# A change to a kernel

A Trainium2 kernel in raw Bass. Each change is traced through the code before it is run; then its result is given, and at the end why.

## The inputs

From the reference program:

~~~python
kernel_name = 'mk_flamingo_gated_d1_seqx_r4_f23f47'
~~~

The reference program's inputs, by name, type and shape:

~~~text
x: float32 [32, 112, 256]
ctx_1024: float32 [32, 375, 256]
g_xattn: float32 [1]
g_ffn: float32 [1]
L0_xattn_Wq: float32 [256, 256]
L0_xattn_bq: float32 [256]
L0_xattn_Wk: float32 [256, 256]
L0_xattn_bk: float32 [256]
L0_xattn_Wv: float32 [256, 256]
L0_xattn_bv: float32 [256]
L0_xattn_Wo: float32 [256, 256]
L0_xattn_bo: float32 [256]
L0_ffn_r1_w: float32 [128, 262]
L0_ffn_r1_b: float32 [128]
L0_ffn_r2_w: float32 [32, 128]
L0_ffn_w_up: float32 [32, 1024, 256]
L0_ffn_w_down: float32 [32, 256, 512]
L0_ffn_a_up: float32 [16, 256, 256]
L0_ffn_a_down: float32 [16, 256, 128]
~~~

## The kernel

This version passes the check below. Parts that the changes do not touch are left out, as marked.

~~~python
from contextlib import ExitStack
import numpy as np
import concourse.bass as bass
from concourse import mybir
F32 = mybir.dt.float32
BF16 = mybir.dt.bfloat16
I32 = mybir.dt.int32
ALU = mybir.AluOpType
ACT = mybir.ActivationFunctionType
X = mybir.AxisListType.X
NB, T, C = 32, 112, 256
NH, DH = 16, 16
WINDOW = 128
assert T <= WINDOW
GB = 4
NG = NB // GB
NT = GB * T
HU = 4
NU = NH // HU
GU = GB * NU
# ... lines 21 to 26 stand in the diff
ROW = C + NE
FIND = 8
FINDS = -(-CAP // FIND)
PAD = FIND * FINDS
HALF = PAD // 2
WAKE = 8
assert HALF % FIND == 0 and HC <= HALF
NCH, CHB = 4, NB // 4
GROUP_OF = (4, 4, 8, 16)
LISTS = len(GROUP_OF)
FIRST_OF = [sum(GROUP_OF[:g]) for g in range(LISTS + 1)]
assert FIRST_OF[LISTS] == NE
LCH = [128 // n for n in GROUP_OF]
LT = [NB // n * T for n in LCH]
LIST_BANKS = (3, 6, 7, 2)
LAST_ROUNDS = {11: (0,), 12: (1,), 13: (2, 3)}
RANKS, FOUND_AHEAD = 4, 5
LIST_PARTS = RANKS + FINDS + 1
LIST_STEPS = {
    1: [(e, k) for e in (0, 1) for k in (2, 2, 3, 3, 4, 4, 4)],
    2: [(1, 4), (2, 4), (2, 4), (3, 2), (3, 3)] + [(3, 4)] * 4 + [(e, k) for e in (4, 5) for k in (2, 3, 3, 4, 4, 4, 4)],
    3: [(6, 4), (7, 4), (8, 4), (8, 4)] + [(e, k) for e in range(9, 13) for k in (2, 3, 4, 4, 4)]}
BASES_IN, PLACED_IN = {2: 2, 7: 3}, {2: 1, 6: 2, 14: 3}
LISTED = 16
STARTED = {1: RANKS + FOUND_AHEAD, 2: 0, 3: 0}
LIST_AT = [(at, g, STARTED[g] + n) for g, steps in LIST_STEPS.items() for n, at in enumerate(steps)]
assert all(STARTED[g] + len(steps) >= LIST_PARTS for g, steps in LIST_STEPS.items())
# ... lines 54 to 59 left out
ABOVE, NOWHERE = float(2 << DBITS), float(3 << DBITS - 1)
KE = INTER // 128
KD = KE + 1
WE_COLS = 2 * 2 * INTER + KE * C
WA_COLS = 2 * 2 * AINTER + C
SCALE = 0.05
TAB = {}
_at = 0
for _name, _n in (("ident", 128), ("cos", T), ("sin", T), ("causal", T), ("parity", 2),
                  ("rev", NE), ("chunk", 128), ("seek", PAD), ("spare", 2), ("share", 1)):
    TAB[_name] = slice(_at, _at + _n)
    _at += _n
TAB_COLS = _at
TAB_FIRST = TAB["parity"].stop
def table():
    t = np.zeros((128, TAB_COLS), np.float32)
    t[:, TAB["ident"]] = np.eye(128)
    half = DH // 2
    freq = (1.0 / 10000.0 ** (np.arange(half, dtype=np.float32) / half)).astype(np.float32)
    ang = np.arange(T, dtype=np.float32)[None, :] * freq[:, None]
    row = np.arange(128)
    t[:, TAB["cos"]] = np.cos(ang)[row % half]
    t[:, TAB["sin"]] = np.sin(ang)[row % half] * np.where(row % DH < half, -1.0, 1.0)[:, None]
    q = np.arange(T)
    t[:T, TAB["causal"]] = np.where(q[None, :] > q[:, None], -1e30, 0.0)
    t[:, TAB["rev"]] = 1 - np.arange(NE) / NE
# ... lines 86 to 92 stand in the diff
BOUND_COLS = (CANDS + 1) * ROUNDS + CANDS + 1
SRT_COLS = BOUND_COLS + 4 * ROUNDS
def search_table():
    t = np.zeros((128, SRT_COLS), np.float32)
    for r, step in enumerate(STEPS_OF):
        t[:, r * (CANDS + 1):r * (CANDS + 1) + CANDS] = -step
        t[:, BOUND_COLS + 4 * r:BOUND_COLS + 4 * r + 4] = [0.5 - 3 * step, 0.5 - 2 * step, step - 0.5, 2 * step - 0.5]
    return t
LAYOUTS = sorted(set(GROUP_OF))
LAY, LAY_COLS = {}, 0
for _n in LAYOUTS:
    LAY[_n] = (slice(LAY_COLS, LAY_COLS + _n), slice(LAY_COLS + _n, LAY_COLS + _n + 1))
    LAY_COLS += _n + 1
PARTS_OF = [n // NCH for n in LCH]
REGROUP = sum(PARTS_OF)
WAY = {"regroup": [sum(PARTS_OF[:g]) for g in range(LISTS)], "spread": REGROUP,
       "chunk": {n: REGROUP + LISTS + 2 * i for i, n in enumerate(LAYOUTS)},
       "before": {n: REGROUP + LISTS + 2 * i + 1 for i, n in enumerate(LAYOUTS)}}
WAYS = REGROUP + LISTS + 2 * len(LAYOUTS)
def lists_table():
    t = np.zeros((128, LAY_COLS), np.float32)
    row = np.arange(128)
    for n in LAYOUTS:
        t[:, LAY[n][0]] = (row[:, None] % n) == np.arange(n)[None, :]
        t[:, LAY[n][1]] = (row // n * (NB // (128 // n) * T) - TOKENS)[:, None]
    return t
def ways_table():
    t = np.zeros((128, WAYS, 128), np.float16)
    row = np.arange(128)
    for g, n in enumerate(GROUP_OF):
        chunk, expert = row // n, FIRST_OF[g] + row % n
        for h in range(PARTS_OF[g]):
            t[:, WAY["regroup"][g] + h] = (row[:, None] == chunk // PARTS_OF[g] * NE + expert) & (chunk % PARTS_OF[g] == h)
        t[:, WAY["spread"] + g] = row[:, None] == expert
    for n in LAYOUTS:
        t[:, WAY["chunk"][n]] = row[:, None] % n == row[None, :] % n
        t[:, WAY["before"][n]] = t[:, WAY["chunk"][n]] * (row[:, None] // n < row[None, :] // n)
# ... lines 130 to 135 left out
        self.sem = sem
    def __call__(self, eng):
        eng.sem_inc(self.sem, 1)
class Chain:
    def __init__(self, eng, sem):
        self.eng, self.sem, self.base, self.n = eng, sem, 0, 0
# ... lines 142 to 150 left out
    def leave(self, trips):
        assert self.n == self.per_trip, (self.sem, self.n, self.per_trip)
# ... lines 153 to 173 left out
EARLY_ROWS = (slice(0, 16), slice(16, 24), slice(24, 28))
# ... lines 175 to 179 left out
HIDDEN_ROWS, HIDDEN_BANK = 11, 1
TABLES = 13
SETUP = 2
def at_step(s, lag, front, own, prev):
    found = []
    for kind, items in enumerate(KINDS):
        items = FRONT_FIRST if kind == 0 and not own else items
        for n, (when, what, j) in enumerate(items):
            when += lag
            if kind == 0:
                assert when < STEPS
# ... lines 191 to 199 left out
BS, BO, BM = (0, 1, 2, 3), 4, (5, 6, 7)
BANKS_FIRST = {("K", 0): BM[0], ("K", 1): BM[1], ("V", 0): BM[2], ("X", 0): BS[2], ("X", 1): BS[3],
# ... lines 202 to 212 left out
def program(nc, d, ctx):
    def sb(name, shape, dt=F32):
        return ctx.enter_context(nc.sbuf_tensor(name, shape, dt))
    def sem(name):
        return ctx.enter_context(nc.semaphore(name))
    tab = sb("tab", [128, TAB_COLS])
    ident = tab[:, TAB["ident"]]
    wts = sb("wts", [T, NB, NE])
    hpre = sb("hpre", [HID, TOKENS])
    we = [[sb(f"we{s}{j}", [128, WE_COLS]) for j in range(2)] for s in range(2)]
# ... lines 223 to 225 left out
    r2t = sb("r2t", [HID, NE])
# ... lines 227 to 229 left out
    needed, same, half = sb("needed", [128, CANDS + 1], F16)[:], sb("same", [128, 128], F16)[:], sb("half", [128, 128], F16)[:]
# ... lines 231 to 235 left out
    banks += [ctx.enter_context(nc.psum_tensor(f"bank{i}", [128, 512], F32)) for i in range(4, 8)]
    ARENA = 25440
    arena = sb("arena", [128, ARENA])
    used = [0]
    def take(parts, shape, dt=F32):
        n = int(np.prod(shape))
        words = n if dt in (F32, I32) else (n + 1) // 2
        a = arena[:, used[0]:used[0] + words]
        used[0] += words
        assert used[0] <= ARENA, used[0]
        a = a if dt == F32 else a.bitcast(dt)
        names = "abcd"[:len(shape)]
        if len(shape) > 1:
            a = a.rearrange(f"p ({' '.join(names)}) -> p {' '.join(names)}", **dict(zip(names, shape)))
        return a[0:parts]
    wq, wk, wv = (take(128, [2, C]) for _ in range(3))
    ctxt = [take(128, [2, NT]) for _ in range(2)]
    xin = take(T, [GB, C])
    xn = take(T, [GB, C])
    xnt = take(128, [2, NT])
    proj = [take(128, [NT]) for _ in range(2)]
    prot = [take(128, [NT]) for _ in range(2)]
    assert NG % 2 == 0
    qt = [take(128, [2, NT])]
    kt = [take(128, [2, NT])]
    free_early = used[0]
    qt.append(take(128, [2, NT]))
    kt.append(take(128, [2, NT]))
# ... lines 264 to 270 stand in the diff
    mv1, mv2, mv3 = (take(T, [GB, 2]) for _ in range(3))
    rs1, rs2, tmp4 = (take(T, [GB]) for _ in range(3))
    bns = take(T, [GB, 6])
    kz = [take(128, [2, 2, T]) for _ in range(2)]
    vx = [take(T, [GB * NH // 2, 4, DH]) for _ in range(2)]
    nmx = [take(T, [2, HU]) for _ in range(2)]
    pr = [take(T, [HU, T]) for _ in range(2)]
    prt = [take(T, [HU, T]) for _ in range(4)]
    den = [take(T, [NH]) for _ in range(2)]
    rden, rdenx = take(T, [NH]), take(T, [C])
# ... lines 281 to 289 stand in the diff
    used[0] = 0
    prb, w0, w1 = (take(T, [NB, NE]) for _ in range(3))
    top8, key8 = (take(T, [NB, 8]) for _ in range(2))
    sc = take(T, [CHB, NCH, NE])
    sc_flat = sc.rearrange("p j c e -> p (j c e)")
    col = [take(T, [NB]) for _ in range(4)]
    assert used[0] <= free_early
    se = take(128, [CHB * T])
    digit_bits = [take(128, [CHB * T], I32) for _ in range(DIGITS)]
    digit = [take(128, [CHB * T], F16) for _ in range(DIGITS)]
    live = [digit[0]] + [take(128, [CHB * T], F16) for _ in range(DIGITS - 1)]
    over = take(128, [CHB * T], F16)
    junk = [take(128, [CHB * T], F16) for _ in range(CANDS)]
    reached, scalar_cand = take(128, [CANDS + 1]), take(128, [2])
    cnt = take(128, [4], F16)
    found = take(128, [DIGITS])
    lay = take(128, [LAY_COLS])
    ways = take(128, [WAYS, 128], F16)
    bound, low = take(128, [2], F16), [take(128, [1]) for _ in range(2)]
    bound_of = take(128, [LISTS, 2])
    kept = [None] + [take(128, [LT[g]], F16) for g in range(1, LISTS)]
    ranks = [take(128, [max(LT)], BF16) for _ in range(4)]
    bases = take(128, [LISTS, 2])
    at = [take(128, [PAD], I32).bitcast(mybir.dt.uint32) for _ in range(LISTS)]
    row_id = [take(128, [PAD]) for _ in range(LISTS)]
    ones = take(128, [T])
    used[0] = 0
    xr = [take(HC, [2, ROW]) for _ in range(4)]
    xet = [take(128, [2, CAP]) for _ in range(2)]
    th = [take(128, [CAP]) for _ in range(2)]
    gs = [take(128, [CAP]) for _ in range(2)]
    hh = [take(128, [KD, CAP]) for _ in range(2)]
    yt = [take(128, [2, CAP]) for _ in range(2)]
    yr = [take(HC, [2, C]) for _ in range(2)]
    fill = hpre[0:HC, 0:2 * ROW].rearrange("p (s c) -> p s c", s=2)
    zero = hpre[0:HC, 0:2 * C].rearrange("p (s c) -> p s c", s=2)
# ... lines 326 to 331 stand in the diff
    s_xin = sem("x_in")
    s_ctx = [sem("ctx_in0"), sem("ctx_in1")]
    s_mv1, s_rs1, s_xn, s_xnt = sem("mean1"), sem("rstd1"), sem("xn_ready"), sem("xnt_ready")
    s_xb = sem("bias_added")
    s_m = [sem("front_written"), sem("out_written"), sem("route_written")]
    s_mf = [sem("front_read"), sem("out_read"), sem("route_read")]
    s_proj, s_rot, s_rope, s_kz, s_v = (sem(n) for n in ("proj_ready", "rotated", "roped", "kz_ready", "v_ready"))
    s_s, s_mx, s_exp, s_ptr = sem("scores_ready"), sem("max_ready"), sem("exp_ready"), sem("probs_turned")
    s_pte = [sem("prt_even"), sem("prt_odd")]
    s_pv, s_rden, s_rdx, s_rt, s_rdent, s_att, s_x1 = (sem(n) for n in (
        "pv_done", "rden_ready", "rden_spread", "rden_turned", "rden_kept", "att_ready", "x1_ready"))
    s_ln2, s_rs2, s_mv3, s_st, s_xout, s_xfc = (sem(n) for n in (
        "ln2_stats", "rstd2", "xf_stats", "stats_ready", "x1_stored", "xf_kept"))
    s_mean, s_size, s_zc = sem("xf_mean"), sem("xf_sizes"), sem("zeros_counted")
    s_xft, s_ln2a = sem("xft_ready"), sem("xf_ready")
    s_dve, s_pool = sem("vector_chain"), sem("pool_chain")
    x_rows = d["x"].rearrange("(n p) c -> p n c", p=T)
    o_rows = d["out"][0:TOKENS, :].rearrange("(n p) c -> p n c", p=T)
    t_rows = d["rows"][0:TOKENS, :].rearrange("(n p) c -> p n c", p=T)
    block = ctx.enter_context(nc.Block())
    plain = Plain(sem("waits_carried"))
    GV = {}
    for s, per in ((s_mv1, 1), (s_rs1, 1), (s_xn, 1), (s_xb, 1), (s_xnt, 2), (s_proj, 4), (s_rot, 4),
                   (s_rope, 4), (s_kz, GB), (s_v, 2), (s_s, GU), (s_mx, GU // 2), (s_exp, GU), (s_ptr, GU),
                   (s_pte[0], GU // 2), (s_pte[1], GU // 2), (s_pv, GU // 2), (s_att, GB),
                   (s_rden, GB), (s_rdx, GB), (s_rt, GB), (s_rdent, GB), (s_x1, GB), (s_ln2, 1), (s_ln2a, 1), (s_mean, 1), (s_size, 1), (s_zc, 1), (s_rs2, 1), (s_mv3, 1), (s_st, 1),
                   (s_xft, 3), (s_xout, 16), (s_xfc, 16)):
# ... lines 359 to 381 left out
    def keep_warm(times, weights, data, bank=BS[0]):
        for _ in range(times):
            nc.tensor.matmul(banks[bank][0:T, 0:NT], weights, data, start=True, stop=True)
# ... lines 385 to 390 left out
    def load_expert(e, j):
        for i in range(PIECES):
            cols = slice(i * PIECE, (i + 1) * PIECE)
            nc.sync.dma_start(we[j // 2][j % 2][:, cols], d["w_experts"][e][:, cols]).then_inc(w_sem[j], 16)
# ... lines 395 to 412 left out
    assert EARLY_ROWS[-1].stop == EARLY
    LATE = slice(EARLY, NB)
    def bound_at(r):
        at = r * (CANDS + 1) + CANDS
        return srt[:, at:at + 1]
    def ahead(r, first, n):
        at = BOUND_COLS + 4 * r + first
        return srt[:, at:at + n]
    def routing_scalar(act):
        def shifted_exp(rows, count):
            act.wait_ge(s_sub, count)
            nc.scalar.activation(w0[:, rows, :], w0[:, rows, :], ACT.Exp).then_inc(s_e, 1)
# ... lines 425 to 441 left out
    def logits(pe, rows, bank, start=0):
        for b in range(rows.start, rows.stop):
            pe.wait_ge(s_mf[2], FIRST[2] + len(ROUTE) * (b // GB + 1))
            at = start + (b - rows.start) * NE
# ... lines 446 to 448 left out
    def routing_tensor(pe):
        logits(pe, LATE, BS[0])
        for j in range(CHB):
            if j % GB == 0:
                pe.wait_ge(s_scr, j // GB + 1)
            last = nc.tensor.transpose(banks[2 + j // GB][:, (j % GB) * T:(j % GB + 1) * T],
                                       sc_flat[:, j * 128:(j + 1) * 128], ident[0:T, 0:T])
# ... lines 456 to 481 left out
        for h in range(2):
            if h == 1:
                pe.wait_ge(s_wake, 1)
                keep_warm(3, ident[0:T, 0:T], tab[0:T, 0:NT])
# ... lines 486 to 495 left out
        nc.tensor.matmul(out, ways[:, WAY["before"][n], :], counts[:, g, 1:3], start=True, stop=False)
# ... lines 497 to 499 left out
    def shift_logits(dve, link, rows, bank, count, start=0):
        n = rows.stop - rows.start
        dve.wait_ge(s_lg, count)
        lg = banks[bank][0:T, start:start + n * NE].rearrange("p (b e) -> p b e", e=NE)
        link(nc.vector.tensor_reduce(col[0][:, rows], lg, X, ALU.max))
        link(nc.vector.tensor_tensor(w0[:, rows, :], lg, over_e(col[0][:, rows]), ALU.subtract))
        dve.sem_inc(s_sub, 1)
    def choose(dve, link, rows, part, count):
        n = rows.stop - rows.start
        c = [a[:, rows] for a in col]
        p, u, v = (a[:, rows, :] for a in (prb, w0, w1))
        second = lambda a: over_e(a[:, rows, 1])
# ... lines 512 to 517 left out
        elif part in (2, 6):
            values, out = (prb, top8) if part == 2 else (w0, key8)
            for b in range(rows.start, rows.stop):
# ... lines 521 to 524 left out
        elif part == 4:
            link(nc.vector.scalar_tensor_tensor(u, v, 0.0, over_b(tab[0:T, TAB["rev"]], n), ALU.is_ge, ALU.mult))
# ... lines 527 to 530 left out
        elif part == 8:
            for b in range(rows.start, rows.stop, min(n, CHB)):
                at = slice(b, b + min(n, CHB))
# ... lines 534 to 537 left out
    def token_weights(link, part):
# ... lines 539 to 544 left out
        else:
            chunk = part - 3
            at = slice(chunk * CHB, (chunk + 1) * CHB)
            nc.vector.tensor_tensor(wts[:, at, :], sc[:, :, chunk, :], over_e(col[3][:, at]), ALU.mult).then_inc(s_wts, 1)
    def search_setup(link):
# ... lines 550 to 552 left out
        nc.vector.tensor_copy(same, tab[:, TAB["chunk"]])
        nc.vector.tensor_scalar(half, tab[:, TAB["chunk"]], 0.5, None, ALU.mult)
        for g in range(LISTS):
            nc.vector.tensor_copy(place[g][:, LT[g]:], tab[:, TAB["seek"]])
        link(nc.vector.tensor_scalar(shift, tab[:, TAB["seek"]], -1.0, None, ALU.add))
    def routing_vector(dve, link):
# ... lines 559 to 563 left out
        def take_digit(k, h):
            half_of = slice(h * GB * T, (h + 1) * GB * T)
# ... lines 566 to 568 left out
        def to_float(k, h):
            half_of = slice(h * GB * T, (h + 1) * GB * T)
# ... lines 571 to 626 left out
        for i in range(FINDS):
            last = find(0, i)
            if (i + 1) * FIND == HALF:
                link(last)
                list_rows(dve, link, 0, slice(0, HALF))
# ... lines 632 to 637 left out
        list_rows(dve, link, 0, slice(HALF, PAD))
# ... lines 639 to 642 left out
    def list_part(dve, link, g, part, digits=None, sums=None):
# ... lines 644 to 666 left out
        elif part == RANKS + FINDS:
            list_rows(dve, link, g, slice(0, PAD))
# ... lines 669 to 671 left out
    def list_rows(dve, link, g, some):
        row = row_id[g][:, some]
        link(nc.vector.scalar_tensor_tensor(row, at[g][:, some], lay[:, LAY[GROUP_OF[g]][1]], shift[:, some], ALU.add, ALU.subtract))
        link(nc.vector.scalar_tensor_tensor(row, at[g][:, some], float(LT[g]), row, ALU.is_lt, ALU.mult))
        dve.sem_inc(s_found, 1)
    def list_slots(dve, g, h, rows):
        dve.wait_ge(s_placed, h + 1 if g == 0 else 2 * g + 2)
        return nc.vector.tensor_scalar(slot_row[:, h, FIRST_OF[g]:FIRST_OF[g + 1]], rows, tab[0:HC, TAB["spare"]][:, h:h + 1], None,
# ... lines 680 to 692 left out
    def experts_pool(pool):
# ... lines 694 to 696 left out
        def fetch(e, h):
            nc.gpsimd.indirect_dma_start(xr[e % 4][:, h, :], None, d["rows"], bass.IndirectOffsetOnAxis(
                ap=slot_row[:, h, e:e + 1], axis=0)).then_inc(s_xr[e % 4], 16)
        def add(e):
# ... lines 701 to 704 left out
            for h in range(2):
                if e == NE - 1 and h == 1:
                    pool.wait_ge(s_yr, NE + 1)
                nc.gpsimd.indirect_dma_start(d["out"], bass.IndirectOffsetOnAxis(
                    ap=slot_row[:, h, e:e + 1], axis=0), yr[e % 2][:, h, :], None,
# ... lines 710 to 724 left out
    def experts_scalar(act):
# ... lines 726 to 728 left out
        def expert(e, j, last):
            for k in range(KD):
# ... lines 731 to 733 left out
                nc.scalar.activation(th[m % 2], banks[m % 4][:, 0:CAP], ACT.Tanh, scale=0.5).then_inc(s_th, 1)
# ... lines 735 to 747 left out
    def experts_vector(dve, link):
        def turned(e, j, halves=False):
            dve.wait_ge(s_yw, e + 1)
            wait(dve, s_added, 32 * (e - 1))
            for h in range(2):
                last = nc.vector.tensor_scalar(yr[j % 2][:, h, :], banks[7][0:HC, h * C:(h + 1) * C],
                                               xr[j][:, h, bass.ds(C + e, 1)], None, ALU.mult)
                if halves or h == 1:
# ... lines 756 to 787 left out
    def experts_tensor(pe):
        def turn_rows(e, j, loads):
            pe.wait_ge(s_xr[j], 32 * loads)
            wait(pe, s_xet, e)
            for c in range(2):
                for h in range(2):
                    last = nc.tensor.transpose(banks[4][:, c * CAP + h * HC:c * CAP + (h + 1) * HC],
                                               xr[j][:, h, c * 128:(c + 1) * 128], ident[0:HC, 0:HC])
            last.then_inc(s_xrt, 1)
        def up(e, j, k):
            n, m = KD * e + k, KD * j + k
            wait(pe, s_hh, n - 3)
            w, width, at = (we[j // 2][j % 2], INTER, k * 128) if k < KE else (wa[j // 2], AINTER, 0)
# ... lines 801 to 806 left out
        def down(e, j, k):
# ... lines 808 to 810 left out
            w, col0 = (we[j // 2][j % 2], 4 * INTER + k * C) if k < KE else (wa[j // 2], 4 * AINTER)
# ... lines 812 to 816 left out
        def turn_back(e, j):
# ... lines 818 to 821 left out
            for h in range(2):
                for o in range(2):
                    last = nc.tensor.transpose(banks[7][0:HC, h * C + o * 128:h * C + (o + 1) * 128],
                                               yt[j % 2][:, o, h * HC:(h + 1) * HC], ident)
# ... lines 826 to 857 left out
        keep_warm(1, ident[0:T, 0:T], tab[0:T, 0:NT])
        list_bases(pe, 1, banks[7][:, 0:2])
        keep_warm(3, ident[0:T, 0:T], tab[0:T, 0:NT])
# ... lines 861 to 868 left out
    def _(sp):
# ... lines 870 to 873 left out
        for dst, name in ((wo, "wo"), (r1t, "r1t"), (r1s, "r1s"), (r1b, "r1b"), (r2t[:], "r2t")):
            nc.sync.dma_start(dst, d[name]).then_inc(s_const, 16)
        def fill_slots():
            sp.wait_ge(s_filled, 1)
            nc.sync.dma_start(d["rows"][TOKENS:TOKENS + CAP, :].rearrange("(s p) c -> p s c", p=HC),
# ... lines 879 to 881 left out
        def group(g, par, front, own, prev, _=1):
# ... lines 883 to 889 left out
                plain(sp)
                wait(sp, s_xb, g + 1)
                plain(sp)
                nc.sync.dma_start(xin, x_rows[:, bass.ds(GB * (g + 1), GB), :]).then_inc(s_xin, 16)
                if not prev:
                    fill_slots()
                    load_pair(0, 0)
                    nc.sync.dma_start(srt, d["search"]).then_inc(s_dig, 16)
            if prev:
                wait(sp, s_x1, GB * g)
                plain(sp)
                nc.sync.dma_start(o_rows[:, bass.ds(GB * (g - 1), GB), :], x1[1 - par]).then_inc(s_xout, 16)
            if prev:
                wait(sp, s_ln2a, g)
                plain(sp)
                nc.sync.dma_start(t_rows[:, bass.ds(GB * (g - 1), GB), 0:C], xf).then_inc(s_xfc, 16)
        sp.sem_inc(s_xfc, 1)
        groups(nc.sync.Fori, group)
        attention_done(sp)
        nc.sync.dma_start(lay, d["lists"]).then_inc(s_lay, 16)
        nc.sync.dma_start(ways, d["ways"]).then_inc(s_lay, 16)
        load_pair(1, 1)
        sp.wait_ge(s_wts, NCH)
        nc.sync.dma_start(t_rows[:, :, C:C + NE], wts[:]).then_inc(s_wout, 16)
        experts_sync(sp)
    @block.gpsimd
# ... lines 916 to 921 stand in the diff
            wait(pool, s_mv1, n + 1)
            plain(pool)
            link(nc.gpsimd.tensor_scalar(tmp4, mv1[:, :, 1], 1e-5, None, ALU.add))
            signal(pool, nc.gpsimd.tensor_tensor(rs1, tmp4, half_pow[:, 0:4], ALU.pow), s_rs1, n + 1)
        def add_bias(n, par):
            wait(pool, s_xin, 16 * (n + 1))
            pool.wait_ge(s_gate, 3)
            wait(pool, s_ln2a, n - 1)
            wait(pool, s_xout, 16 * (n - 1))
            for b in range(GB):
                last = nc.gpsimd.tensor_tensor(x1[par][:, b, :], xin[:, b, :], gbo, ALU.add)
            signal(pool, last, s_xb, n + 1)
        def rope(n, par, z):
            wait(pool, s_rot, 4 * n + z + 1)
            link(nc.gpsimd.tensor_tensor(prot[z % 2].rearrange("p (b t) -> p b t", b=GB),
                                         prot[z % 2].rearrange("p (b t) -> p b t", b=GB),
                                         tab[:, TAB["sin"]].unsqueeze(1).to_broadcast([128, GB, T]), ALU.mult))
            if z < 2:
                wait(pool, s_kz, GB * (n - 1))
                dst = kt[par][:, z, :]
            else:
                wait(pool, s_s, GU * (n - 1))
                dst = qt[par][:, z - 2, :]
            signal(pool, nc.gpsimd.tensor_tensor(dst, pcos[z % 2], prot[z % 2], ALU.add), s_rope, 4 * n + z + 1)
        def spread(n, par, b):
            if b == 0:
                wait(pool, s_rope, 4 * n + 2)
            wait(pool, s_s, GU * n + NU * (b - 1))
            signal(pool, nc.gpsimd.tensor_tensor(
                kz[b % 2], kt[par][:, :, b * T:(b + 1) * T].unsqueeze(2).to_broadcast([128, 2, 2, T]),
                tab[:, TAB["parity"]].unsqueeze(1).unsqueeze(3).to_broadcast([128, 2, 2, T]),
                ALU.mult), s_kz, GB * n + b + 1)
        def ln2_rstd(r):
            wait(pool, s_ln2, r + 1)
            plain(pool)
            link(nc.gpsimd.tensor_scalar(tmp4, mv2[:, :, 1], 1e-5, None, ALU.add))
            signal(pool, nc.gpsimd.tensor_tensor(rs2, tmp4, half_pow[:, 0:4], ALU.pow), s_rs2, r + 1)
        def router_stats(r):
# ... lines 960 to 965 stand in the diff
            link(nc.gpsimd.tensor_scalar(tmp4, tmp4, float(C), None, ALU.mult))
            signal(pool, nc.gpsimd.tensor_tensor(st[:, :, 4], tmp4, half_pow[:, 4:8], ALU.pow), s_st, r + 1)
        def group(g, par, front, own, prev, _=1):
            if own:
                spread(g, par, 1)
            if front:
                ln1_rstd(g + 1)
                rope(g + 1, 1 - par, 0)
            if own:
                spread(g, par, 2)
            if front:
                rope(g + 1, 1 - par, 1)
                if not own:
                    spread(g + 1, 1 - par, 0)
            if prev:
                ln2_rstd(g - 1)
            if front and own:
                rope(g + 1, 1 - par, 2)
            if own:
                spread(g, par, 3)
            if front and own:
                rope(g + 1, 1 - par, 3)
            if prev:
                router_stats(g - 1)
            if front:
                add_bias(g + 1, 1 - par)
# ... lines 992 to 997 left out
    def _(act):
# ... lines 999 to 1001 left out
        nc.scalar.dma_start(tab[:, 0:TAB_FIRST], d["table"][:, 0:TAB_FIRST]).then_inc(s_tab, 16)
        nc.scalar.dma_start(gbo, d["bo"].partition_broadcast(T)).then_inc(s_bo, 16)
        nc.scalar.dma_start(bvb, d["bv"].partition_broadcast(T)).then_inc(s_const, 16)
        nc.scalar.dma_start(tab[:, TAB_FIRST:], d["table"][:, TAB_FIRST:]).then_inc(s_const, 16)
        act.wait_ge(s_gl, 16)
        nc.scalar.activation(gates[:, 0:2], gates[:, 0:2], ACT.Tanh).then_inc(s_gate, 1)
        act.wait_ge(s_gate, 2)
        def item(q, par, kind, what, j, n, first, tail):
            src = banks[BANKS_FIRST[what, j] if first else BM[kind]]
            if what == "H" and tail:
                src = banks[BS[HIDDEN_BANK]]
            wait(act, s_m[kind], len(KINDS[kind]) * q + n + 1)
            if what == "X":
                if j == 0:
                    wait(act, s_proj, 4 * q)
                nc.scalar.copy(xnt[:, :, 2 * j * T:2 * (j + 1) * T],
                               src[:, 0:4 * T].rearrange("p (c t) -> p c t", c=2)).then_inc(s_xnt, 1)
                act.wait_ge(s_xnt, 2 * q + j + 1)
                act.sem_inc(s_mf[kind], 1)
            elif what in "KQ":
                z = j + (2 if what == "Q" else 0)
                wait(act, s_rot, 4 * q + z - 1)
                nc.scalar.activation(proj[z % 2], src[:, 0:NT], ACT.Identity, bias=bqk[:, z:z + 1],
                                     scale=1.0 if z < 2 else DH ** -0.5).then_inc(s_proj, 1)
                act.wait_ge(s_proj, 4 * q + z + 1)
                act.sem_inc(s_mf[kind], 1)
            elif what == "T":
                nc.scalar.copy(xft[:, :, 2 * j * T:2 * (j + 1) * T],
                               src[:, 0:4 * T].rearrange("p (c t) -> p c t", c=2)).then_inc(s_xft, 1)
# ... lines 1031 to 1038 stand in the diff
                act.wait_ge(s_fo, 16 * 2)
                nc.scalar.activation(hpre[:, bass.ds(q * NT, NT)], src[:, 0:NT], ACT.Gelu,
                                     bias=r1b[:, 0:1]).then_inc(s_mf[kind], 1)
                if tail:
                    nc.scalar.activation(spare[:, 1:2], gates[:, 2:3], ACT.Exp)
        def items(g, par, s, front, own, prev, early):
            for kind, back, what, j, n in at_step(s, 0, front, own, prev):
                if what not in "VO" and (what in "XTS" and s % 2 == 0) == early and not (own and (what, j) == ("K", 0)):
                    item(g - back, (par + back) % 2, kind, what, j, n, front and not own, not front and not own)
            for kind, back, what, j, n in at_step(s, 1, front, own, prev) if own and early else ():
                if (what, j) == ("K", 0):
                    item(g - back, (par + back) % 2, kind, what, j, n, False, False)
        def group(g, par, front, own, prev, _=1):
            for s in range(STEPS):
                for back, u in unit_at(s, TURN, own, prev):
                    if u % 2 == 1:
                        wait(act, s_ptr, GU * (g - back) + u + 1)
                        wait(act, s_pv, GU // 2 * (g - back) + u // 2 - 1)
                        nc.scalar.copy(prt[u % 4].rearrange("p a b -> p (a b)"),
                                       banks[BS[u % 4]][0:T, 0:HU * T]).then_inc(s_pte[1], 1)
                items(g, par, s, front, own, prev, True)
                if own:
                    wait(act, s_mx, GU // 2 * g + s // 2 + 1)
                    wait(act, s_ptr, GU * g + s - 1)
                    b, k = s // NU, s % NU
                    if k == 0:
# ... lines 1065 to 1088 left out
                if not front and step in RAISED:
                    h = RAISED.index(step)
                    act.wait_ge(s_sub, h + 1)
                    rows = EARLY_ROWS[h]
                    nc.scalar.activation(w0[:, rows, :], w0[:, rows, :], ACT.Exp).then_inc(s_e, 1)
# ... lines 1094 to 1099 left out
    def _(dve):
# ... lines 1101 to 1121 left out
        def rotate(n, z):
# ... lines 1123 to 1127 left out
            nc.vector.tensor_tensor(pcos[z % 2].rearrange("p (b t) -> p b t", b=GB),
                                    proj[z % 2].rearrange("p (b t) -> p b t", b=GB),
                                    tab[:, TAB["cos"]].unsqueeze(1).to_broadcast([128, GB, T]),
                                    ALU.mult).then_inc(s_rot, 1)
        def rotate_first(z, some):
            n = some.stop - some.start
            cols = slice(some.start * T, some.stop * T)
# ... lines 1135 to 1139 left out
            each = lambda name: tab[:, TAB[name]].unsqueeze(1).to_broadcast([128, n, T])
# ... lines 1141 to 1146 left out
        def values(q, par, j, kind, n, bank):
            wait(dve, s_m[kind], len(KINDS[kind]) * q + n + 1)
            wait(dve, s_pv, GU // 2 * (q - 1))
            for b in range(2):
                last = nc.vector.tensor_tensor(
                    vx[par][:, (2 * j + b) * (NH // 2):(2 * j + b + 1) * (NH // 2), 0:4:3, :],
                    bank[0:T, b * C:(b + 1) * C].rearrange("p (h two d) -> p h two d", two=2, d=DH),
# ... lines 1154 to 1157 left out
        def residual(q, par, b, kind, n):
            wait(dve, s_m[kind], len(KINDS[kind]) * q + n + 1)
            wait(dve, s_xb, q + 1)
            signal(dve, nc.vector.scalar_tensor_tensor(x1[par][:, b, :], banks[BM[kind]][0:T, 0:C], gates[0:T, 0:1],
                                                       x1[par][:, b, :], ALU.mult, ALU.add),
                   s_x1, GB * q + b + 1)
            dve.sem_inc(s_mf[kind], 1)
        def residual_stats(q, par, b):
            if b == GB - 2:
                for i in range(GB - 1):
                    last = nc.vector.bn_stats(bns[:, i, :], x1[par][:, i, :])
                link(last, plain)
                for i in range(GB - 1):
                    last = nc.vector.bn_aggr(mv2[:, i, :], bns[:, i, :])
                link(last)
            if b == GB - 1:
                link(nc.vector.bn_stats(bns[:, b, :], x1[par][:, b, :]), plain)
                link(nc.vector.bn_aggr(mv2[:, b, :], bns[:, b, :]))
                dve.sem_inc(s_ln2, 1)
        def ln2_apply(r, par):
            wait(dve, s_rs2, r + 1)
            wait(dve, s_xfc, 1 + 16 * r)
            for b in range(GB):
                last = nc.vector.tensor_scalar(xf[:, b, :], x1[par][:, b, :], mv2[:, b, 0:1], rs2[:, b:b + 1],
                                               ALU.subtract, ALU.mult)
            signal(dve, last, s_ln2a, r + 1)
        def xf_stats(r, part):
            if part == "mean":
                for b in range(GB):
                    last = nc.vector.bn_stats(bns[:, b, :], xf[:, b, :])
                link(last, plain)
                for b in range(GB):
# ... lines 1190 to 1195 stand in the diff
            elif part == "max":
                link(nc.vector.tensor_reduce(st[:, :, 3], xf, X, ALU.max))
                dve.sem_inc(s_mv3, 1)
            else:
                wait(dve, s_size, r + 1)
                for b in range(GB):
                    last = nc.vector.tensor_scalar(size[:, b, :], size[:, b, :], 1e-6, None, ALU.is_lt, ALU.add,
                                                   accum_out=st[:, b, 5:6])
                last.then_inc(s_zc, 1)
        def group(g, par, front, own, prev, _=1):
            for s in range(STEPS):
                for back, u in unit_at(s, DENOM, own, prev):
                    if u % NU == 0:
                        wait(dve, s_exp, GU * (g - back) + u + NU)
                        nc.vector.reciprocal(rden, den[u // NU % 2]).then_inc(s_rden, 1)
                for back, u in unit_at(s, ATT, own, prev):
                    if u % NU == 0:
                        wait(dve, s_rdent, GB * (g - back) + u // NU + 1)
                        wait(dve, s_pv, GU // 2 * (g - back) + (u + NU) // 2)
                        nc.vector.tensor_tensor(attt.rearrange("p c t -> p (c t)"), banks[BO][:, 0:2 * T],
                                                rdent.rearrange("p c t -> p (c t)"), ALU.mult).then_inc(s_att, 1)
                if own and s % 2 == 0:
                    wait(dve, s_s, GU * g + s + 2)
                    nc.vector.tensor_reduce(nmx[s // 2 % 2], pairs[s // 2 % 2][0:T, :, 0:HU * T].rearrange(
                        "p u (h k) -> p u h k", h=HU), X, ALU.max, negate=True).then_inc(s_mx, 1)
                for back, u in unit_at(s, TURN, own, prev):
# ... lines 1222 to 1250 left out
                if front and s in rotates:
# ... lines 1252 to 1254 left out
                    else:
                        rotate_first(z, slice(0, 1))
# ... lines 1257 to 1259 left out
                if own and not prev and s < 2:
                    rotate_first(2 + s, slice(1, GB))
# ... lines 1262 to 1267 left out
                if not front and step in SHIFTED:
                    h = SHIFTED.index(step)
                    rows = EARLY_ROWS[h]
                    shift_logits(dve, link, rows, BM[0], rows.stop // GB, rows.start // GB % GB * GB * NE)
# ... lines 1272 to 1282 left out
        nc.vector.tensor_copy(identb, tab[0:T, TAB["ident"]][:, 0:T]).then_inc(s_setup, 1)
        nc.vector.tensor_copy(causalb, tab[0:T, TAB["causal"]]).then_inc(s_setup, 1)
# ... lines 1285 to 1288 left out
    def _(pe):
        def hidden_rows(out):
            for c in range(2):
                nc.tensor.matmul(out[:, 0:NT], r1t[:, c, :], xft[:, c, :], start=(c == 0), stop=False)
        def item(q, par, loads, kind, what, j, n, first, tail, between):
# ... lines 1294 to 1298 left out
            if what in "XT":
                rows = xn if what == "X" else xf
# ... lines 1301 to 1304 left out
                for c in range(2):
                    for h in range(2):
                        last = nc.tensor.transpose(out[:, (2 * c + h) * T:(2 * c + h + 1) * T],
                                                   rows[:, 2 * j + h, c * 128:(c + 1) * 128], ident[0:T, 0:T])
            elif what in "KQ":
                if what == "K":
                    pe.wait_ge(s_ctx[par], 16 * loads)
                else:
                    wait(pe, s_xnt, 2 * (q + 1))
                w, src = (wk, ctxt[par]) if what == "K" else (wq, xnt)
                for c in range(2):
                    last = nc.tensor.matmul(out[:, 0:NT], w[:, c, j * 128:(j + 1) * 128], src[:, c, :],
                                            start=(c == 0), stop=(c == 1))
            elif what == "O":
                wait(pe, s_att, GB * q + j + 1)
                for c in range(2):
                    last = nc.tensor.matmul(out[0:T, 0:C], attt[:, c, :], wo[:, c, :],
                                            start=(c == 0), stop=(c == 1))
            elif what == "V":
                pe.wait_ge(s_ctx[par], 16 * loads)
                for h in range(2):
                    for c in range(2):
                        last = nc.tensor.matmul(out[0:T, h * C:(h + 1) * C],
                                                ctxt[par][:, c, (2 * j + h) * T:(2 * j + h + 1) * T], wv[:, c, :],
                                                start=(c == 0), stop=(c == 1))
            elif what == "S":
# ... lines 1331 to 1338 stand in the diff
                    out = banks[BS[HIDDEN_BANK]]
# ... lines 1340 to 1346 stand in the diff
            if s == 0 and not prev:
                pe.wait_ge(s_q0, 2)
            elif s == (0 if prev else NU):
                wait(pe, s_rope, 4 * (g + 1))
            if k == 0:
                wait(pe, s_kz, GB * g + b + 1)
            for i in range(2):
                wait(pe, s_pte[i], GU // 2 * g + s // 2 - 1)
                nc.tensor.matmul(banks[BS[(s + i) % 4]][0:T, 0:HU * T], identb,
                                 causalb.unsqueeze(1).to_broadcast([T, HU, T]), start=True, stop=False)
            for t in range(2):
                for i in range(2):
                    rows = slice(32 * (k + i), 32 * (k + i) + 32)
                    last = nc.tensor.matmul(banks[BS[(s + i) % 4]][0:T, 2 * t * T:2 * (t + 1) * T],
                                            qt[par][rows, t, b * T:(b + 1) * T], kz[b % 2][rows, t, :, :],
                                            start=False, stop=(t == 1))
                    if t == 1:
                        last.then_inc(s_s, 1)
        def turn(q, u):
            wait(pe, s_exp, GU * q + u + 1)
            for j in range(HU):
                last = nc.tensor.transpose(banks[BS[u % 4]][0:T, j * T:(j + 1) * T], pr[u % 2][:, j, :],
                                           ident[0:T, 0:T])
            last.then_inc(s_ptr, 1)
        def weigh(q, par, u):
            b, k = u // NU, u % NU
# ... lines 1373 to 1378 left out
            for j in range(HU):
                for i in range(2):
                    h = head_of(k + i, j)
                    rows = slice(32 * (k + i), 32 * (k + i) + 32)
                    last = nc.tensor.matmul(
                        banks[BO][rows, j // 2 * T:(j // 2 + 1) * T],
# ... lines 1385 to 1387 left out
        def turn_sums(q, b):
            wait(pe, s_rdx, GB * q + b + 1)
            for c in range(2):
                last = nc.tensor.transpose(banks[BO][:, (2 + c) * T:(3 + c) * T], rdenx[:, c * 128:(c + 1) * 128],
                                           ident[0:T, 0:T])
# ... lines 1393 to 1397 left out
        def early_logits(early):
# ... lines 1399 to 1404 left out
            logits(pe, slice(early * GB, (early + 1) * GB), BM[0], early % GB * GB * NE)
        def group(g, par, front, own, prev, loads=1):
            for s in range(STEPS):
# ... lines 1408 to 1434 left out
                if not front and not own:
                    for early in LOGITS.get(s + STEPS, ()):
                        early_logits(early)
                    if s == HIDDEN_ROWS:
                        pe.wait_ge(s_xft, 3 * (NG - 1) + 2)
# ... lines 1440 to 1443 left out
        pe.wait_ge(s_setup, 1)
        ones_like = warm.bitcast(BF16)
        keep_warm(WARM, ones_like[:, 0:T], ones_like)
        pe.wait_ge(s_wk, 16)
        pe.sem_inc(s_mf[2], FIRST[2])
        groups(nc.tensor.Fori, group)
        routing_tensor(pe)
        experts_tensor(pe)
def kernel(**inputs):
    import concourse.bacc as bacc
    from concourse.bass_utils import run_bass_kernel_spmd
    a = {n: np.asarray(v) for n, v in inputs.items()}
    halves = lambda w: np.ascontiguousarray(w.T.reshape(2, 128, -1).transpose(1, 0, 2))
    up = a["L0_ffn_w_up"].transpose(0, 2, 1).reshape(NE, 2, 128, 2 * INTER).transpose(0, 2, 1, 3).reshape(NE, 128, -1)
    down = a["L0_ffn_w_down"].transpose(0, 2, 1).reshape(NE, KE, 128, C).transpose(0, 2, 1, 3).reshape(NE, 128, -1)
    aup = a["L0_ffn_a_up"].transpose(0, 2, 1).reshape(NGRP, 2, 128, 2 * AINTER).transpose(0, 2, 1, 3)
    adown = a["L0_ffn_a_down"].transpose(0, 2, 1)
    r1 = a["L0_ffn_r1_w"]
    ctx_t = a["ctx_1024"][:, :T].transpose(2, 0, 1).reshape(2, 128, NG, NT).transpose(2, 1, 0, 3)
    arrays = {
        "x": a["x"].reshape(TOKENS, C),
        "ctx": ctx_t,
        "table": table(),
        "search": search_table(), "lists": lists_table(), "ways": ways_table(),
        "wq": halves(a["L0_xattn_Wq"]), "wk": halves(a["L0_xattn_Wk"]),
        "wv": halves(a["L0_xattn_Wv"]), "wo": halves(a["L0_xattn_Wo"]),
# ... lines 1470 to 1476 stand in the diff
    }
    arrays = {f"{n}_in": np.ascontiguousarray(v) for n, v in arrays.items()}
    nc = bacc.Bacc("TRN2", target_bir_lowering=False, num_devices=1)
    d = {n[:-3]: nc.dram_tensor(n, v.shape, mybir.dt.from_np(v.dtype), kind="ExternalInput").ap()
         for n, v in arrays.items()}
    d["out"] = nc.dram_tensor("rows_out", (TOKENS + CAP, C), F32, kind="ExternalOutput").ap()
    d["rows"] = nc.dram_tensor("rows", (TOKENS + CAP, ROW), F32).ap()
    build(nc, d)
    r = run_bass_kernel_spmd(nc, [arrays], core_ids=[0])
    return r.results[0]["rows_out"][:TOKENS].reshape(NB, T, C)
~~~

## The check

Each version is built for the chip and then run in the instruction-level simulator with its race detector on. The run must end, and the outputs must be finite and agree with the reference within bounds. A version can fail by a data race, a semaphore race, a deadlock, NaN or inf, wrong values, a read of memory that it has not written, or a refusal by the build. The simulator fills memory that was never written with NaN and refuses most reads of bytes that still belong to an earlier tile.

## Change 1, to the kernel above

~~~diff
--- before.py
+++ after.py
@@ -21,6 +21,8 @@
 NE, NGRP, INTER, AINTER = 32, 16, 512, 128
 HID = 128
 NST = 6
+QR = 32
+assert GB * QR == 128
 TOKENS = NB * T
 CAP = int(1.25 * TOKENS / NE)
 HC = CAP // 2
@@ -86,7 +88,7 @@
     t[:, TAB["parity"]] = (row[:, None] // DH) % 2 == np.arange(2)[None, :]
     t[:, TAB["chunk"]] = (row[:, None] % NE) == (row[None, :] % NE)
     t[:, TAB["seek"]] = 1 + np.arange(PAD)
-    t[:, TAB["share"]] = np.where(row == NST - 1, 1.0 / C, 1.0)[:, None]
+    t[:, TAB["share"]] = np.where(row % QR == NST - 1, 1.0 / C, 1.0)[:, None]
     t[:, TAB["spare"]] = TOKENS + row[:, None] + HC * np.arange(2)[None, :]
     return t
 STEPS_OF = [4 ** (ROUNDS - 1 - r) for r in range(ROUNDS)]
@@ -264,7 +266,7 @@
     wo = take(128, [2, C])
     bqk = take(128, [4])
     bvb, gbo = take(T, [C]), take(T, [C])
-    r1t, r1s = take(128, [2, HID]), take(NST, [HID])
+    r1t, r1s = take(128, [2, HID]), take(128, [HID])
     r1b = take(128, [1])
     identb, causalb = take(T, [T], BF16), take(T, [T], BF16)
     half_pow = take(T, [8])
@@ -281,9 +283,9 @@
     rdent, attt = take(128, [2, T]), take(128, [2, T])
     x1 = [take(T, [GB, C]) for _ in range(2)]
     xf = take(T, [GB, C])
-    st = take(T, [GB, NST])
+    st = take(T, [GB, QR])
     xft = we[1][0][:, 0:2 * NT].rearrange("p (c t) -> p c t", c=2)
-    stt = we[1][0][0:NST, 2 * NT:3 * NT]
+    stt = we[1][0][:, 2 * NT:2 * NT + T]
     pcos = [we[1][1][:, i * NT:(i + 1) * NT] for i in range(2)]
     warm = we[1][0][0:T, 0:NT // 2]
     size = we[1][0][0:T, 3 * NT:3 * NT + GB * C].rearrange("p (b c) -> p b c", b=GB)
@@ -326,6 +328,7 @@
     s_tab, s_const, s_wv = sem("tables_in"), sem("weights_in"), sem("value_weights_in")
     s_q0 = sem("first_queries_roped")
     s_wk, s_wq, s_bqk, s_bo = sem("key_weights_in"), sem("query_weights_in"), sem("qk_bias_in"), sem("out_bias_in")
+    s_stz = sem("statistics_cleared")
     s_filled, s_gl = sem("filling_made"), sem("gates_in")
     s_fo = sem("filling_out")
     s_setup, s_gate = sem("vector_setup"), sem("gates_ready")
@@ -916,6 +919,7 @@
     def _(pool):
         link = Chain(pool, s_pool)
         nc.gpsimd.memset(hpre[0:HC, 0:2 * ROW], 0.0).then_inc(s_filled, 1)
+        nc.gpsimd.memset(st, 0.0).then_inc(s_stz, 1)
         nc.gpsimd.memset(half_pow[:, 0:4], -0.5)
         link(nc.gpsimd.memset(half_pow[:, 4:8], 0.5))
         def ln1_rstd(n):
@@ -960,6 +964,7 @@
             wait(pool, s_mean, r + 1)
             plain(pool)
             link(nc.gpsimd.tensor_scalar(tmp4, mv3[:, :, 1], float(C) / (C - 1), None, ALU.mult))
+            pool.wait_ge(s_stz, 1)
             link(nc.gpsimd.tensor_tensor(st[:, :, 1], tmp4, half_pow[:, 4:8], ALU.pow))
             link(nc.gpsimd.tensor_tensor(tmp4, mv3[:, :, 0], mv3[:, :, 0], ALU.mult))
             link(nc.gpsimd.tensor_tensor(tmp4, tmp4, mv3[:, :, 1], ALU.add), plain)
@@ -1031,8 +1036,7 @@
                 act.wait_ge(s_xft, 3 * q + j + 1)
                 act.sem_inc(s_mf[kind], 1)
             elif what == "S":
-                nc.scalar.activation(stt, src[0:NST, 0:NT], ACT.Copy,
-                                     scale=tab[0:NST, TAB["share"]]).then_inc(s_xft, 1)
+                nc.scalar.activation(stt, src[:, 0:T], ACT.Copy, scale=tab[:, TAB["share"]]).then_inc(s_xft, 1)
                 act.wait_ge(s_xft, 3 * q + 3)
                 act.sem_inc(s_mf[kind], 1)
             elif what == "H":
@@ -1190,6 +1194,7 @@
                     last = nc.vector.bn_aggr(mv3[:, b, :], bns[:, b, :])
                 link(last)
                 dve.sem_inc(s_mean, 1)
+                dve.wait_ge(s_stz, 1)
                 nc.vector.tensor_copy(st[:, :, 0], mv3[:, :, 0])
             elif part == "min":
                 link(nc.vector.tensor_reduce(st[:, :, 2], xf, X, ALU.min))
@@ -1331,8 +1336,7 @@
                 wait(pe, s_st, q + 1)
                 wait(pe, s_mv3, q + 1)
                 wait(pe, s_zc, q + 1)
-                for b in range(GB):
-                    last = nc.tensor.transpose(out[0:NST, b * T:(b + 1) * T], st[:, b, :], ident[0:T, 0:T])
+                last = nc.tensor.transpose(out[:, 0:T], st.rearrange("p b n -> p (b n)"), ident[0:T, 0:T])
             elif what == "H":
                 wait(pe, s_xft, 3 * (q + 1))
                 if tail:
@@ -1340,7 +1344,10 @@
                 else:
                     hidden_rows(out)
                 between()
-                last = nc.tensor.matmul(out[:, 0:NT], r1s, stt, start=False, stop=True)
+                for b in range(GB):
+                    rows = slice(QR * b, QR * (b + 1))
+                    last = nc.tensor.matmul(out[:, b * T:(b + 1) * T], r1s[rows, :], stt[rows, :],
+                                            start=False, stop=(b == GB - 1))
             last.then_inc(s_m[kind], 1)
         def scores(g, par, s, prev):
             b, k = s // NU, s % NU
@@ -1470,7 +1477,7 @@
         "bqk": np.concatenate([a["L0_xattn_bk"].reshape(2, 128), a["L0_xattn_bq"].reshape(2, 128)]).T,
         "bv": a["L0_xattn_bv"], "bo": a["L0_xattn_bo"],
         "gates": np.concatenate([a["g_xattn"], a["g_ffn"]]),
-        "r1t": halves(r1[:, :C]), "r1s": r1[:, C:].T, "r1b": a["L0_ffn_r1_b"].reshape(HID, 1),
+        "r1t": halves(r1[:, :C]), "r1s": np.tile(np.pad(r1[:, C:].T, ((0, QR - NST), (0, 0))), (GB, 1)), "r1b": a["L0_ffn_r1_b"].reshape(HID, 1),
         "r2t": a["L0_ffn_r2_w"].T,
         "w_experts": np.concatenate([up, down], axis=2),
         "w_adapters": np.concatenate([aup.reshape(NGRP, 128, -1), adown], axis=2),
~~~

### Trace

1. The hunks in order.
- `QR = 32`, with `GB * QR == 128` asserted.
- Table column `share`: 1/C on rows with `row % 32 == 5`.
- `r1s` grows from [6, 128] to [128, 128].
- `st` grows from [112, 4, 6] to [112, 4, 32]; `stt` becomes `we[1][0][:, 896:1008]`, on 128 partitions.
- New semaphore `s_stz`.
- GpSimd: `memset(st, 0.0).then_inc(s_stz, 1)`.
- GpSimd `router_stats`: `wait_ge(s_stz, 1)` before the write of `st[:, :, 1]`.
- ScalarE item "S": copies `src[:, 0:T]`, 128 partitions, into `stt`.
- VectorE `xf_stats`: `wait_ge(s_stz, 1)` before the write of `st[:, :, 0]`.
- TensorE item "S": one transpose into `out[:, 0:112]` in place of four.
- TensorE item "H": four matmuls on row slices 0:32, 32:64, 64:96 and 96:128, all into `out`.
- Host: `r1s` is padded to 32 rows and tiled 4 times.

2. Arena space. `take` counts free-dimension words only. `r1s` keeps 128 words. `st` goes from 24 to 128 words, a growth of 104 against `ARENA = 25440` and `assert used[0] <= ARENA`. The printed takes of the first phase add up as follows.
- wq/wk/wv 1536, ctxt 1792, xin 1024, xn 1024, xnt 896, proj 896, prot 896, qt[0] 896, kt[0] 896: 9856.
- qt[1] and kt[1] 1792: 11648.
- wo 512, bqk 4, bvb and gbo 512, r1t 256, r1s 128, r1b 1, identb and causalb 112, half_pow 8: 13181.
- mv 24, rs 12, bns 24, kz 896, vx 2·32·64 = 4096, nmx 16, pr 896, prt 1792, den 32, rden 16, rdenx 256: 21241.
- rdent and attt 448, x1 2048, xf 1024, st 128: 24889.

Nothing is left out of the print between these takes. The sum is 24889 words (99556 bytes) against 25440 words (101760 bytes), 551 words spare. The arena tensor keeps its size, so the SBUF total does not move.

3. Who writes all of `st` before the wide transpose reads it? The transpose now reads columns 6..31 of each batch row, and only the memset writes those. TensorE waits on `s_st`. GpSimd signals `s_st` at the end of `router_stats`, after `pool.wait_ge(s_stz, 1)`, and `s_stz` rises on the memset's completion. The pad columns therefore hold 0.0 when read.

4. Can the memset overwrite a statistic? The GpSimd writes of columns 1 and 4 follow its `s_stz` wait. The VectorE write of column 0 follows `dve.wait_ge(s_stz, 1)`. Columns 2, 3 and 5 ("min", "max", the zero count) carry no such wait of their own. They are covered once the "mean" part has run on the same engine. The lines that order the parts inside `group` are left out. `s_stz` is incremented once and every wait is for 1, so only one increment can meet it. The memset waits on nothing, so the new waits cannot form a cycle.

5. The transpose and the copy. The input is `st` as [112, 128], and the output is `out[:, 0:112]` with identity [112, 112]. This is the same form as `transpose(banks[..][:, ...T], sc_flat[:, j*128:(j+1)*128], ident[0:T, 0:T])`: 112 fp32 columns inside one bank. Output partition 32b+n holds statistic n of batch row b. ScalarE reads exactly `src[:, 0:T]`, all of it just written. Its scale is `tab[:, share]`, a [128, 1] SBUF pointer, equal to 1/256 at partitions 5, 37, 69 and 101, which are the zero-count rows for b = 0..3. The increments of `s_m`, `s_xft` and `s_mf` stay at one per item, matching `(s_xft, 3)`.

6. Aliasing of `stt`. It now covers columns 896..1008 of `we[1][0]` on all partitions. `xft` holds 0..896 and `size` starts at 3·448 = 1344, so nothing overlaps. `load_pair(1, 1)` comes after `attention_done(sp)`. The ScalarE write of `stt` for group q+1 follows TensorE's "S" item of q+1, through `wait(act, s_m[kind], ...)`. The Trainium skill, "TensorE: Matmul & The Clock Gate", states that matmuls start and end in program order, so the reads of "H" for q have ended by then, provided "H" of q is issued earlier. The item order in `KINDS` is left out.

7. Values of "H". The host `r1s` is [6, 128] padded to [32, 128] and tiled to [128, 128], which fits the new take. For b = 0, rows 0:32 write columns 0..112. For b = 1, rows 32:64 write columns 112..224. For b = 3, rows 96:128 write columns 336..448. Each product sums six real rows and 26 rows of 0·0. `hidden_rows` opens the group with `start=(c == 0)` over columns 0..448 on 128 partitions, so the written-bits are set, and the `start=False` matmuls add. The arithmetic equals the old single matmul. Both operands start at partition 32b and the output starts at 0, which are legal tile positions.

8. Do the four matmuls collide in PSUM? Each has K = 32 with operands at partitions 0, 32, 64 and 96, so each occupies a different row tile. The same TensorE page states that matmuls in distinct row groups run concurrently, starting a few nanoseconds apart. All four write `out`, one bank (`BM[kind]`, or `banks[BS[HIDDEN_BANK]]` in the tail). M = 128, so each covers all four quadrants. They are issued back to back, with no wait and no increment between them, and only `last.then_inc(s_m[kind], 1)` follows.

9. Do disjoint columns save them? The Trainium skill, "PSUM — Partial Sum Buffer", states that different row tiles may not access one bank at the same time and that software must synchronise them. It gives as measured that two such writes into one bank and quadrant raise the collision error from 4 fp32 columns up, and here each writes 112. Program order fixes start and end order but allows overlap. In `scores`, by contrast, consecutive matmuls on `rows = slice(32 * (k + i), ...)` go to different banks, `BS[(s + i) % 4]`, so the two row tiles never share a bank. In `weigh` the sliced `rows` are output partitions, and therefore different quadrants. The new loop has neither separation. The matmul for b = 1 conflicts with the one for b = 0, in the first "H" item (q = 0) and in every later one.

10. Weighing. The printed space sum fits, the pad columns are written before they are read, the semaphore counts agree and the arithmetic is right. Two points stay open on unprinted lines: the order of the VectorE parts relative to the `s_stz` wait, and the item order in `KINDS`. The fault that the printed lines show on every schedule is the set of four unsynchronised row-tile matmuls into one bank and quadrant. The forecast is a PSUM bank conflict, reported as a data race at the first "H" item.

Verdict before the run: it fails with a data race (chance of passing: 22 in 100).

### Result

The version failed with a data race.

~~~text
PsumBankConflict: PSUM bank conflict (core 0): PE WRITE(bank7) and the earlier PE WRITE(bank7) both use PSUM bank 7, partitions 0-31, and nothing orders them: the earlier instruction is PE instruction #467 and engine PE is only synchronized with PE instructions through #450. PSUM collision: two Tensor Engine matmuls from different row tiles (stationary operands at SBUF partitions 0 and 32, tiling mode 32x128) write the same PSUM bank quadrant (partitions 0-127 and 0-127) without ordering. The PE array runs different row tiles of one tiling mode concurrently; on trn2 this is NRT error 1004 (PSUM_COLLISION) at 4 or more fp32 columns per matmul and silently wrong sums at 1-2 columns.
Prior Instruction I-5659 :  PE Matmult out=[dt.float32@bank7_set:[[512, 128], [1, 112]]] in=[dt.float32@we10_set+896:[[3072, 32], [1, 112]], dt.float32@arena_set+12932:[[25440, 32], [1, 128]]] start_tensor_calc=False stop_tensor_calc=False tile_size=(32, 128) tile_position=(0, 0) 
Current Instruction I-5660 :  PE Matmult out=[dt.float32@bank7_set+112:[[512, 128], [1, 112]]] in=[dt.float32@we10_set+99200:[[3072, 32], [1, 112]], dt.float32@arena_set+827012:[[25440, 32], [1, 128]]] start_tensor_calc=False stop_tensor_calc=False tile_size=(32, 128) tile_position=(32, 0) 
~~~

## Trying a fix

Steps 8 and 9 found this: instructions I-5659 and I-5660, on row tiles (0, 0) and (32, 0), both write bank7 unordered. The repair needs one row tile for all four matmuls; a block-diagonal `r1s` keeps the wide transpose and copy and needs no semaphore.

~~~diff
--- before.py
+++ after.py
@@ -267,5 +267,5 @@
     bqk = take(128, [4])
     bvb, gbo = take(T, [C]), take(T, [C])
-    r1t, r1s = take(128, [2, HID]), take(128, [HID])
+    r1t, r1s = take(128, [2, HID]), take(128, [GB, HID])
     r1b = take(128, [1])
     identb, causalb = take(T, [T], BF16), take(T, [T], BF16)
@@ -1346,6 +1346,5 @@
                 between()
                 for b in range(GB):
-                    rows = slice(QR * b, QR * (b + 1))
-                    last = nc.tensor.matmul(out[:, b * T:(b + 1) * T], r1s[rows, :], stt[rows, :],
+                    last = nc.tensor.matmul(out[:, b * T:(b + 1) * T], r1s[:, b, :], stt,
                                             start=False, stop=(b == GB - 1))
             last.then_inc(s_m[kind], 1)
@@ -1478,5 +1477,5 @@
         "bv": a["L0_xattn_bv"], "bo": a["L0_xattn_bo"],
         "gates": np.concatenate([a["g_xattn"], a["g_ffn"]]),
-        "r1t": halves(r1[:, :C]), "r1s": np.tile(np.pad(r1[:, C:].T, ((0, QR - NST), (0, 0))), (GB, 1)), "r1b": a["L0_ffn_r1_b"].reshape(HID, 1),
+        "r1t": halves(r1[:, :C]), "r1s": np.kron(np.eye(GB, dtype=np.float32), np.pad(r1[:, C:].T, ((0, QR - NST), (0, 0)))).reshape(128, GB, HID), "r1b": a["L0_ffn_r1_b"].reshape(HID, 1),
         "r2t": a["L0_ffn_r2_w"].T,
         "w_experts": np.concatenate([up, down], axis=2),
~~~

All four matmuls now have K = 128 on one tile position, so queue order suffices. Weights outside block b are zero and every row of `stt` is finite, so the sums stay. `r1s` grows by 384 words: 24889 + 384 = 25273, below 25440. The new risk is that the shifted arena tiles meet a later-phase tile written early by a left-out line. That seems unlikely, since those tiles likely follow the attention phase. Chance of passing: 87 in 100.

The patched version passed the check.

The run confirms that four full-height matmuls on a block-diagonal `r1s` pass with right values, in the simulator alone (the patched version was not run on a chip). The patch cures the fault. It gives up the K = 32 row tiles and takes 384 more arena words. That the shifted tiles meet nothing written early was a guess at left-out lines, and this run found no conflict there. The try says that the repair needs one row tile for all four matmuls. That is too strong: a wait between the row-tiled matmuls would also order their writes.

## Why change 1 failed

The rule is in the message and in the Trainium skill, "PSUM — Partial Sum Buffer": different row tiles of one tiling mode run concurrently and may not write one bank quadrant unsynchronised. At 112 columns a chip would raise error 1004 (not run).

Before the change, one matmul with `r1s` and `stt` on partitions from 0 wrote all the columns, so that tiling mode had no second row tile in the item to collide with.

The trace in hindsight. Steps 8 and 9 decided it and hold. The message does not name the trip; "q = 0" is likely. The sum of step 2 recounts to 24889.

Steps 4 and 6 rested on left-out lines: the order of the VectorE parts and the item order in `KINDS`. The patched version keeps the `s_stz` waits and the `stt` write unchanged, so its pass closes both doubts for the simulator only. The trace named no second fault, and the run showed none.

To carry over. When a change slices matmul operands into 32-partition pieces at different start partitions, check where the outputs land. Matmuls on different row tiles of one tiling mode must not write the same PSUM bank and quadrant without a wait or an explicit drain between them; disjoint columns and program order do not suffice.
